# Expert-output combine in the second scan pass redistributed over ScalarE, GpSimd and VectorE, C-weight prescale moved to ScalarE, and the wait for the expert stores moved into the second pass

A Trainium2 kernel in raw Bass, reviewed for correctness before it was run.

## The reference

~~~python
import numpy as np
import jax
import jax.numpy as jnp
def _softmax(x, axis=-1):
    return jax.nn.softmax(x, axis=axis)
def _gelu(x):
    return jax.nn.gelu(x, approximate=True)
def _silu(x):
    return jax.nn.silu(x)
def _sigmoid(x):
    return jax.nn.sigmoid(x)
def _layernorm(x, axis=-1, eps=1e-05):
    m = jnp.mean(x, axis=axis, keepdims=True)
    v = jnp.var(x, axis=axis, keepdims=True)
    return (x - m) / jnp.sqrt(v + eps)
def _scatter_add(tgt, idx, src, axis=0):
    return tgt.at[idx].add(src)
def _segment_sum(src, seg, n):
    return jax.ops.segment_sum(src, seg, n)
kernel_name = 'mk_prb_d1_jaxref_r4_b363d1'
def setup_inputs(seed: int=0):
    np.random.seed(seed)
    _w = jnp.asarray
    def _L0_attn_setup():
        import jax, jax.numpy as jnp
        import numpy as np
        BSZ, L, D, N = (2, 512, 256, 16)
        key = jax.random.key(seed)
        ks = jax.random.split(key, 6)
        x = jax.random.normal(ks[0], (BSZ, L, D), dtype=jnp.float32)
        A = -0.5 - 0.5 * jax.random.uniform(ks[1], (D, N), dtype=jnp.float32)
        s = 1.0 / np.sqrt(D)
        W_delta = jax.random.normal(ks[2], (D, D), dtype=jnp.float32) * s
        delta_bias = jnp.zeros((D,), dtype=jnp.float32)
        W_B = jax.random.normal(ks[3], (D * N, D), dtype=jnp.float32) * s
        W_C = jax.random.normal(ks[4], (D * N, D), dtype=jnp.float32) * s
        return {'x': x, 'A': A, 'W_delta': W_delta, 'delta_bias': delta_bias, 'W_B': W_B, 'W_C': W_C}
    _L0_attn_in = _L0_attn_setup()
    def _L0_ffn_setup():
        import jax, jax.numpy as jnp
        import numpy as np
        E = 8
        K = 2
        D = 256
        P = 1024
        key = jax.random.key(seed)
        ks = jax.random.split(key, 8)
        s = lambda fan_in: 1.0 / np.sqrt(fan_in)
        x = jax.random.normal(ks[0], (2, 512, D), dtype=jnp.float32)
        W1 = jax.random.normal(ks[1], (E, D, P), dtype=jnp.float32) * s(D)
        b1 = jax.random.normal(ks[2], (E, P), dtype=jnp.float32) * 0.01
        W2 = jax.random.normal(ks[3], (E, P, D), dtype=jnp.float32) * s(P)
        b2 = jax.random.normal(ks[4], (E, D), dtype=jnp.float32) * 0.01
        Wr = jax.random.normal(ks[5], (D, E), dtype=jnp.float32) * s(D)
        br = jax.random.normal(ks[6], (E,), dtype=jnp.float32) * 0.01
        return {'x': x, 'W1': W1, 'b1': b1, 'W2': W2, 'b2': b2, 'Wr': Wr, 'br': br}
    _L0_ffn_in = _L0_ffn_setup()
    _d = {'L0_attn_x': _L0_attn_in['x'], 'L0_attn_A': _L0_attn_in['A'], 'L0_attn_W_delta': _L0_attn_in['W_delta'], 'L0_attn_delta_bias': _L0_attn_in['delta_bias'], 'L0_attn_W_B': _L0_attn_in['W_B'], 'L0_attn_W_C': _L0_attn_in['W_C'], 'L0_ffn_W1': _L0_ffn_in['W1'], 'L0_ffn_b1': _L0_ffn_in['b1'], 'L0_ffn_W2': _L0_ffn_in['W2'], 'L0_ffn_b2': _L0_ffn_in['b2'], 'L0_ffn_Wr': _L0_ffn_in['Wr'], 'L0_ffn_br': _L0_ffn_in['br']}
    _x0 = _d['L0_attn_x']
    _d['L0_attn_x'] = jax.random.normal(jax.random.fold_in(jax.random.key(seed), 1), (2, 2048, 256), dtype=_x0.dtype)
    del _x0
    return _d
def reference(L0_attn_x, L0_attn_A, L0_attn_W_delta, L0_attn_delta_bias, L0_attn_W_B, L0_attn_W_C, L0_ffn_W1, L0_ffn_b1, L0_ffn_W2, L0_ffn_b2, L0_ffn_Wr, L0_ffn_br):
    def _L0_attn_ref(x, A, W_delta, delta_bias, W_B, W_C):
        import jax, jax.numpy as jnp
        import numpy as np
        BSZ, L, D, N = (2, 512, 256, 16)
        B_, L_, D_ = x.shape
        N_ = A.shape[1]
        delta = jax.nn.softplus(jnp.einsum('bld,ed->ble', x, W_delta) + delta_bias)
        B_sel = jnp.einsum('bld,ed->ble', x, W_B).reshape(B_, L_, D_, N_)
        C_sel = jnp.einsum('bld,ed->ble', x, W_C).reshape(B_, L_, D_, N_)
        def step(h, inp):
            x_t, delta_t, B_t, C_t = inp
            dA = delta_t[..., None] * A
            A_bar = jnp.exp(dA)
            B_bar = (A_bar - 1.0) / A * B_t
            h = A_bar * h + B_bar * x_t[..., None]
            y_t = jnp.sum(h * C_t, axis=-1)
            return (h, y_t)
        h0 = jnp.zeros((B_, D_, N_), dtype=x.dtype)
        seq = (jnp.moveaxis(x, 1, 0), jnp.moveaxis(delta, 1, 0), jnp.moveaxis(B_sel, 1, 0), jnp.moveaxis(C_sel, 1, 0))
        _, ys = jax.lax.scan(step, h0, seq)
        return jnp.moveaxis(ys, 0, 1)
    def _L0_ffn_ref(x, W1, b1, W2, b2, Wr, br):
        import jax, jax.numpy as jnp
        import numpy as np
        E = 8
        K = 2
        D = 256
        P = 1024
        B, S, _ = x.shape
        xf = x.reshape(B * S, D)
        scores = xf @ Wr + br
        _, top_idx = jax.lax.top_k(scores, K)
        mask = jax.nn.one_hot(top_idx, E, dtype=scores.dtype).sum(-2) > 0
        router_weights = jax.nn.softmax(jnp.where(mask, scores, -jnp.inf), axis=-1)
        h = jax.nn.gelu(jnp.einsum('td,edp->etp', xf, W1) + b1[:, None, :])
        y = jnp.einsum('etp,epd->etd', h, W2) + b2[:, None, :]
        out = jnp.einsum('te,etd->td', router_weights, y)
        return out.reshape(B, S, D)
    x = L0_attn_x
    xn = _layernorm(x, axis=-1)
    x = x + _L0_attn_ref(xn, L0_attn_A, L0_attn_W_delta, L0_attn_delta_bias, L0_attn_W_B, L0_attn_W_C) + _L0_ffn_ref(xn, L0_ffn_W1, L0_ffn_b1, L0_ffn_W2, L0_ffn_b2, L0_ffn_Wr, L0_ffn_br)
    return x
_drawn_inputs = setup_inputs
def setup_inputs(seed=0):
    import zlib
    import numpy as np
    out = dict(_drawn_inputs(seed))
    spreads = {'L0_attn_delta_bias': (0.0, 0.1)}
    factors = {'L0_ffn_b1': 38.052, 'L0_ffn_b2': 25.632, 'L0_ffn_br': 5.714}
    for name, (base, spread) in spreads.items():
        noise = np.random.default_rng([zlib.crc32(name.encode()), seed]).standard_normal(out[name].shape)
        drawn = base * np.exp(spread * noise) if base else spread * noise
        out[name] = jnp.asarray(drawn.astype(out[name].dtype))
    for name, factor in factors.items():
        out[name] = (out[name] * factor).astype(out[name].dtype)
    return out
~~~

## The kernel before

This version passed the check below.

Parts that the change does not touch are left out, as marked.

~~~python
from contextlib import ExitStack
import concourse.bass as bass
import concourse.mybir as mybir
from concourse.alu_op_type import AluOpType as ALU
F32 = mybir.dt.float32
F16 = mybir.dt.float16
I32 = mybir.dt.int32
U32 = mybir.dt.uint32
ACT = mybir.ActivationFunctionType
AX = mybir.AxisListType
P = 128
B, L, D = 2, 2048, 256
T = B * L
N = 16
E = 8
F = 1024
KC = D // P
FC = F // P
NT = T // P
CH = 512
CT = CH // P
NCH = T // CH
RCH = L // CH
EPS = 1e-5
WSCALE = 64.0
BT = 256
BS = BT // P
NBLK = 2 * T // BT + E - 1
NSLOT = NBLK * BT
MAXB = T // BT
BIG = 3.0e38
TILES = KC * N
PIECE = 1024
NPIECE = 4
class Chain:
    def __init__(self, eng, sem):
        self.eng, self.sem, self.n = eng, sem, 0
    def run(self, ins):
        self.n += 1
        ins.then_inc(self.sem, 1)
        self.eng.wait_ge(self.sem, self.n)
def project_z(nc, keep, out, c, done):
    for hf in range(KC):
        k = 0
        for kc in range(KC):
            for a, b in ((0, 0), (0, 1), (1, 0)):
                k += 1
                ins = nc.tensor.matmul(out[hf][:], keep["Wd"][:, a, kc, hf * P:(hf + 1) * P],
                                       keep["xT"][:, bass.ds(c, 1), b, kc, :].squeeze(1),
                                       start=(k == 1), stop=(k == 3 * KC))
    ins.then_inc(done, 1)
def softplus_parts(nc, act, keep, src, z_ready, z_count, chain, chain_at, taken, ln_done):
    act.wait_ge(z_ready, z_count)
    for hf in range(KC):
        bias = keep["dbias"][:, hf:hf + 1]
        nc.scalar.activation(keep["zt"][:, hf], src[hf][:], ACT.Abs, scale=1.0 / WSCALE, bias=bias).then_inc(chain, 1)
        ins = nc.scalar.activation(keep["rel"][:, hf], src[hf][:], ACT.Relu, scale=1.0 / WSCALE, bias=bias)
        if taken is not None:
            ins.then_inc(taken, 1)
    act.wait_ge(chain, chain_at + KC)
    nc.scalar.activation(keep["zt"][:], keep["zt"][:], ACT.Exp, scale=-1.0).then_inc(chain, 1)
    act.wait_ge(chain, chain_at + (KC + 1))
    nc.scalar.activation(keep["zt"][:], keep["zt"][:], ACT.Ln, bias=1.0).then_inc(ln_done, 1)
def prologue(nc, io, keep, banks, ctx):
    def sb(name, shape, dt):
        return ctx.enter_context(nc.sbuf_tensor(name, shape, dt))
    def sem(name):
        return ctx.enter_context(nc.semaphore(name))
    GN = 2
    GW = GN * D
    NG = N // GN
# ... lines 72 to 87 left out
    ones = sb("ones", [P, P], F16)
    tri = sb("tri", [P, P], F16)
    rev = sb("rev", [P, E], F32)
    thr = sb("thr", [P, MAXB], F32)
    blk = sb("blk", [P, NBLK], F32)
    one_r = sb("one_r", [P, NT * E], F32)
    wscale = sb("wscale", [P, 1], F32)
    zero = keep["yall"][:, NCH - 1, 0, 0:D]
    rel, zt, dcur = keep["rel"], keep["zt"], keep["dcur"]
    small_in = sem("small_in")
    wgrp_in = [sem("wgrp_in0"), sem("wgrp_in1")]
    XP = 4
    x_in = [sem(f"x_in{k}") for k in range(XP)]
# ... lines 101 to 103 left out
    b_lo = sem("b_lo")
    c_hi = sem("c_hi")
    c_lo = sem("c_lo")
    wd_hi = sem("wd_hi")
# ... lines 108 to 129 left out
    WB = keep["WB"][:].rearrange("p h c n d -> p h c (n d)")
    WC = keep["WC"][:].rearrange("p h c n d -> p h c (n d)")
# ... lines 132 to 137 left out
    M = sb("M", [P, E, NT], F32)
# ... lines 139 to 156 left out
    def _(sp):
# ... lines 158 to 165 left out
        with sp.Fori(0, NG // 2) as i:
            for par in range(2):
                sp.wait_ge(b_lo, i * 2 + (par + 1))
                sp.wait_ge(c_lo, i * 2 + (par + 1))
                at = i * (2 * GW) + par * GW
                sp.dma_start(stB[:, par], wb_v[:, :, bass.ds(at, GW)]).then_inc(wgrp_in[par], 16)
                sp.dma_start(stC[:, par], wc_v[:, :, bass.ds(at, GW)]).then_inc(wgrp_in[par], 16)
        sp.wait_ge(zero_set, 1)
        sp.dma_start(io["xs"].rearrange("(p r) d -> p r d", p=P),
                     zero.bitcast(F16).unsqueeze(1).broadcast_to([P, NSLOT // P, 2 * D])).then_inc(keep["zeros_out"], 16)
    @block.gpsimd
    def _(pool):
        pool.sem_inc(c_lo, 2)
        nc.gpsimd.memset(zero, 0.0).then_inc(zero_set, 1)
        nc.gpsimd.memset(ident[:], 0.0)
        nc.gpsimd.memset(tri[:], 1.0)
        nc.gpsimd.memset(ones[:], 1.0)
        nc.gpsimd.memset(wscale[:], WSCALE)
        nc.gpsimd.memset(one_r[:], 1.0).then_inc(consts, 1)
        pool.wait_ge(consts, 1)
        nc.gpsimd.affine_select(out=ident[:], in_=ident[:], compare_op=ALU.not_equal, fill=1.0, base=0,
                                pattern=[[-1, P]], channel_multiplier=1)
        nc.gpsimd.affine_select(out=tri[:], in_=tri[:], compare_op=ALU.is_gt, fill=0.0, base=0,
                                pattern=[[1, P]], channel_multiplier=-1)
        nc.gpsimd.iota(rev[:], pattern=[[-1, E]], base=E, channel_multiplier=0,
                       allow_small_or_imprecise_dtypes=True)
        nc.gpsimd.iota(thr[:], pattern=[[BT, MAXB]], base=0, channel_multiplier=0,
                       allow_small_or_imprecise_dtypes=True)
        nc.gpsimd.iota(blk[:], pattern=[[1, NBLK]], base=0, channel_multiplier=0,
                       allow_small_or_imprecise_dtypes=True).then_inc(consts, 1)
        pool.wait_ge(consts, 2)
        nc.gpsimd.tensor_copy(ident16[:], ident[:]).then_inc(consts, 1)
        with pool.Fori(0, NG // 2) as i:
            for par in range(2):
                pool.wait_ge(c_hi, i * 2 + (par + 1))
                nc.gpsimd.tensor_tensor(stC[:, par], stC[:, par],
                                        wscale[:].unsqueeze(2).broadcast_to(list(stC[:, par].shape)),
                                        ALU.mult).then_inc(c_scaled, 1)
                pool.wait_ge(c_scaled, i * 2 + (par + 1))
                at = i * (2 * GW) + par * GW
                nc.gpsimd.tensor_tensor(WC[:, 1, :, bass.ds(at, GW)], stC[:, par], WC[:, 0, :, bass.ds(at, GW)],
                                        ALU.subtract).then_inc(c_lo, 1)
        pool.wait_ge(ln_ready, 1)
        nc.gpsimd.tensor_tensor(dcur[:, 0], rel[:, 0], zt[:, 0], ALU.add).then_inc(delta_ready, 1)
        pool.wait_ge(delta_ready, 1)
    @block.scalar
    def _(act):
        act.wait_ge(small_in, 80)
        nc.scalar.activation(stWd[:], stWd[:], ACT.Copy, scale=WSCALE).then_inc(act_chain, 1)
        nc.scalar.activation(stWr[:], stWr[:], ACT.Copy, scale=WSCALE).then_inc(act_chain, 1)
        act.wait_ge(act_chain, 2)
        nc.scalar.activation(Wd[:, 0], stWd[:], ACT.Copy).then_inc(wd_hi, 1)
        nc.scalar.activation(Wr[:, 0], stWr[:], ACT.Copy).then_inc(wd_hi, 1)
        act.wait_ge(var_ready, 1)
        nc.scalar.activation(va[:], vb[:], ACT.Sqrt).then_inc(std_ready, 1)
        def weight_group(i, par):
            at = i * (2 * GW) + par * GW
            act.wait_ge(wgrp_in[par], i * 32 + 32)
            nc.scalar.activation(WB[:, 0, :, bass.ds(at, GW)], stB[:, par], ACT.Copy, scale=WSCALE).then_inc(b_hi, 1)
            nc.scalar.activation(WC[:, 0, :, bass.ds(at, GW)], stC[:, par], ACT.Copy, scale=WSCALE).then_inc(c_hi, 1)
        act.sem_inc(xt_done[0], 2)
        with act.Fori(0, NCH // 2) as i:
            for par in range(2):
                act.wait_ge(xn_ready, i * 2 + (par + 1))
                nc.scalar.activation(row_at(0, i, par), xcur[:, par], ACT.Copy).then_inc(row_hi, 1)
            for par in range(2):
                weight_group(i, par)
            for par in range(2):
                act.wait_ge(xt_ready, i * (2 * KC) + (par * KC + 1))
                nc.scalar.activation(xt_at(slice(0, 2), 0, i, par), turned_parts(par, 0), ACT.Copy).then_inc(xt_done[0], 1)
        softplus_parts(nc, act, keep, banks[4:6], z_ready, 1, z_chain, 0, None, ln_ready)
        act.wait_ge(gap_ready, 1)
        nc.scalar.activation(keep["w"][:, 1, :], keep["w"][:, 0, :], ACT.Exp).then_inc(gap_exp, 1)
    @block.vector
    def _(dve):
# ... lines 241 to 273 left out
        with dve.Fori(0, NCH // 2) as i:
            for par in range(2):
                dve.wait_ge(row_lo, i * 2 + (par + 1))
                for q in range(CT):
                    t = i * (2 * CT) + (par * CT + q)
                    ins = v.tensor_scalar(xcur[:, par, q, :], xall[:, bass.ds(t, 1), :].rearrange("p a b -> p (a b)"),
                                          mean[:, bass.ds(t, 1)], rstd[:, bass.ds(t, 1)],
                                          ALU.subtract, ALU.mult)
                ins.then_inc(xn_ready, 1)
            for par in range(2):
                dve.wait_ge(row_hi, i * 2 + (par + 1))
                v.tensor_tensor(row_at(1, i, par), xcur[:, par], row_at(0, i, par), ALU.subtract).then_inc(row_lo, 1)
            for par in range(2):
                at = i * (2 * GW) + par * GW
                dve.wait_ge(b_hi, i * 2 + (par + 1))
                v.scalar_tensor_tensor(WB[:, 1, :, bass.ds(at, GW)], stB[:, par], WSCALE, WB[:, 0, :, bass.ds(at, GW)],
                                       ALU.mult, ALU.subtract).then_inc(b_lo, 1)
            for par in range(2):
                dve.wait_ge(xt_ready, i * (2 * KC) + (par * KC + 2))
                v.tensor_scalar(xt_at(slice(0, 2), 1, i, par), turned_parts(par, 1), 1.0, None,
                                ALU.mult).then_inc(xt_done[1], 1)
        dve.wait_ge(sc_ready, NCH)
        dve.wait_ge(consts, 2)
# ... lines 297 to 344 left out
    def _(pe):
# ... lines 346 to 348 left out
        with pe.Fori(0, NCH // 2) as i:
            for par in range(2):
                pe.wait_ge(row_lo, i * 2 + (par + 1 + 2))
                for done in xt_done:
                    pe.wait_ge(done, i * 2 + (par + 1))
                for kc in range(KC):
                    for b in range(2):
                        for q in range(CT):
                            t = bass.ds(i * (2 * CT) + (par * CT + q), 1)
                            ins = nc.tensor.transpose(turned_parts(par, kc)[:, b, q * P:(q + 1) * P],
                                                      rows[:, t, b, kc * P:(kc + 1) * P].squeeze(1), ident16[:])
                    ins.then_inc(xt_ready, 1)
            for par in range(2):
                for done in xt_done:
                    pe.wait_ge(done, i * 2 + (par + 1 + 2))
                for q in range(CT):
                    n = 0
                    for kc in range(KC):
                        for a, b in ((0, 0), (0, 1), (1, 0), (1, 1)):
                            n += 1
                            ins = mm(banks[6][:, bass.ds(i * (2 * CT * E) + (par * CT + q) * E, E)],
                                     xt_at(a, kc, i, par, q * P, P), Wr[:, b, kc, :],
                                     start=(n == 1), stop=(n == 4 * KC))
                ins.then_inc(sc_ready, 1)
        project_z(nc, keep, banks[4:6], 0, z_ready)
        pe.wait_ge(cnt_ready, 1)
        mm(banks[7][:, 0:E], tri[:], rowc[:], start=True, stop=True)
        mm(banks[7][:, E:2 * E], ones[:], rowc[:], start=True, stop=True).then_inc(cnt_sum, 1)
def scan_phase(nc, io, keep, banks, ctx, row):
    split_weights, combine = row == 0, row == 1
    def sb(name, shape, dt):
        return ctx.enter_context(nc.sbuf_tensor(f"{name}_{row}", shape, dt))
    def sem(name):
        return ctx.enter_context(nc.semaphore(f"{name}_{row}"))
    AR = 4
# ... lines 384 to 408 left out
    U_CR, UX_CR, H_CR, HC_CR, ACC_CR, ST_CR, D_CR = 2, 1, AR, 2, 1, AR, 1
    ACCS = TILES - KC
    Z_AT, Z_LOG, D_NEXT, D_HERE = 3, 6, 20, 2
# ... lines 412 to 420 left out
    if combine:
        gat = xT[:, 0:RCH].rearrange("p a b c d -> p (a b c d)").bitcast(F32).rearrange(
            "p (g q k d) -> p g q k d", g=2, q=CT, k=2)
        ycur = sb("ycur", [P, 2, KC, CH], F32)
        xres = sb("xres", [P, 2, CT, D], F32)
        ob = sb("ob", [P, 2, CT, D], F32)
        sidx = sb("sidx", [P, 2, 2, CT], U32)
        ycur_done = sem("ycur_done")
        idx_done = sem("idx_done")
        turned = sem("turned")
        gathered = [sem("gathered0"), sem("gathered1")]
        xres_in = [sem("xres_in0"), sem("xres_in1")]
        o_ready = sem("o_ready")
        closing_ready = sem("closing_ready")
        o_step = sem("o_step")
        out_sent = [sem("out_sent0"), sem("out_sent1")]
    STEPS = 2 * CT
    def tile(s):
        return s // N, s % N
    def chunk(t, c):
        return t[:, bass.ds(c + row * RCH, 1)].squeeze(1)
    def group_chunk(c, g, last):
        return NCH - 1 if last and g == 0 else c + 3 * g
    def group_at(c, g, last):
        return c * 2 + (1 - g if last else g)
    def group_tiles(c, g, last):
        return bass.ds(group_chunk(c, g, last) * CT, CT)
    def chunks(eng, body):
        if combine:
            with eng.Fori(0, RCH - 1) as c:
                body(c, False)
            body(RCH - 1, True)
        else:
            with eng.Fori(0, RCH) as c:
                body(c, False)
    def add_x(eng, ops, c, g, last, done):
        eng.wait_ge(xres_in[g], c * 16 + 16)
        eng.wait_ge(o_step, group_at(c, g, last) * STEPS + 2 * STEPS)
        ops.tensor_tensor(ob[:, g], ob[:, g], xres[:, g], ALU.add).then_inc(done, 1)
    PIECES = E * NPIECE // RCH
    EPC = E // RCH
    STRIDE = 3
    def store_piece(sp, c, k):
        ex = c * EPC + k // NPIECE
        sp.wait_ge(p_lo, c * PIECES + (k + 1 + 2))
        sp.dma_start(io["wsplit"][bass.ds(ex, 1), :, k % NPIECE, :, :].rearrange("a p h f -> p (a h) f"),
                     whl[:, k % 2]).then_inc(piece_out[k % 2], 16)
    block = ctx.enter_context(nc.Block())
    @block.sync
    def _(sp):
        if split_weights:
            with sp.Fori(0, RCH) as c:
                for k in range(PIECES):
# ... lines 474 to 477 left out
                    if pc < KC:
                        src = io["W1"][bass.ds(ex, 1), pc * P:(pc + 1) * P, :].rearrange("a p f -> p (a f)")
                        sp.dma_start(wst[:, par, :], src).then_inc(piece_in[par], 16)
                    else:
                        fc = (pc - KC) * (FC // 2)
                        src = io["W2"][bass.ds(ex, 1), fc * P:(fc + FC // 2) * P, :]\
# ... lines 484 to 490 left out
        def body(c, last):
            order = (1, 0) if last else (0, 1)
            for g in order:
                sp.wait_ge(o_ready, c * 2 + (g + 1))
                sp.dma_start(xres[:, g], io["x_tok"][:, group_tiles(c, g, last), :]).then_inc(xres_in[g], 16)
            for g in order:
                if last and g == 0:
                    sp.wait_ge(closing_ready, 1)
                else:
                    sp.wait_ge(o_ready, group_at(c, g, last) + 3)
                sp.dma_start(io["out_tok"][:, group_tiles(c, g, last), :], ob[:, g]).then_inc(out_sent[g], 16)
        if combine:
            chunks(sp, body)
            for g in range(2):
                sp.wait_ge(out_sent[g], (RCH + 1) * 16)
    @block.scalar
    def _(act):
# ... lines 508 to 511 left out
        def save_state(c, s):
            act.wait_ge(h_done, c * TILES + (s + 1 + H_CR))
            nc.scalar.activation(state[:, s:s + 1], hb[:, s % AR, CH - 1:CH], ACT.Copy).then_inc(state_saved, 1)
        def body(c, last):
            for s in range(TILES):
# ... lines 517 to 520 left out
                nc.scalar.activation(aexp[:, s % AR], dcur[:, hf, :], ACT.Exp,
                                     scale=A[:, hf, n:n + 1]).then_inc(a_ready, 1)
                if s >= 3:
                    save_state(c, s - 3)
                if s == Z_LOG and not last:
                    act.wait_ge(delta_done, c * 2 + 2)
                    softplus_parts(nc, act, keep, Ops, z_ready, c + 1, z_chain, c * (KC + 1), z_taken, ln_done)
                if split_weights and s % STRIDE == 1 and s // STRIDE < PIECES:
                    k = s // STRIDE
                    par = k % 2
                    act.wait_ge(piece_in[par], (c * (PIECES // 2) + (k // 2 + 1)) * 16)
                    nc.scalar.activation(wst[:, par, :], wst[:, par, :], ACT.Copy, scale=WSCALE).then_inc(p_scaled, 1)
                    act.wait_ge(piece_out[par], (c * (PIECES // 2) + (k // 2 + 1)) * 16)
                    act.wait_ge(p_scaled, c * PIECES + (k + 1))
                    nc.scalar.activation(whl[:, par, 0, :], wst[:, par, :], ACT.Copy).then_inc(p_hi, 1)
                if combine and s in (5, 19) and not (last and s == 5):
                    take_y(c, s // 19, last)
            for s in range(TILES - 3, TILES):
                save_state(c, s)
            if last:
                take_y(c, 0, last)
        def take_y(c, g, last):
            act.wait_ge(acc_done, (c + (1 if last and g == 0 else 0)) * ACCS + 1)
            act.wait_ge(turned, group_at(c, g, last) + 1)
            nc.scalar.activation(ycur[:, g], yall[:, bass.ds(group_chunk(c, g, last), 1)].squeeze(1), ACT.Copy,
                                 scale=1.0 / (WSCALE * WSCALE)).then_inc(ycur_done, 1)
        chunks(act, body)
    @block.gpsimd
    def _(pool):
        pool.sem_inc(ux_done, UX_CR)
# ... lines 551 to 553 left out
            pool.sem_inc(piece_out[0], 16)
            pool.sem_inc(piece_out[1], 16)
            pool.wait_ge(keep["zeros_out"], 16)
        if combine:
            pool.sem_inc(out_sent[0], 16)
            pool.sem_inc(out_sent[1], 16)
            pool.sem_inc(o_ready, 2)
        def body(c, last, scatter=()):
            pool.wait_ge(ux_done, c * TILES + 1)
            nc.gpsimd.tensor_tensor(x32[:], chunk(xT, c)[:, 0], chunk(xT, c)[:, 1], ALU.add).then_inc(x32_done, 1)
            pool.wait_ge(x32_done, c + 1)
            if combine:
                pool.wait_ge(o_ready, c * 2 + 2)
                for g in range(2):
                    ins = nc.gpsimd.tensor_copy(sidx[:, g], keep["slot"][:, :, group_tiles(c, g, last)])
                ins.then_inc(idx_done, 1)
                pool.wait_ge(idx_done, c + 1)
            for s in range(TILES):
                hf, n = tile(s)
                pool.wait_ge(u_done, c * TILES + (s + 1 + U_CR))
                pool.wait_ge(h_done, c * TILES + (s + AR - 1))
                nc.gpsimd.tensor_tensor(uxb[:, s % 2], ub[:, s % 2], x32[:, hf], ALU.mult).then_inc(ux_done, 1)
                if s == D_HERE:
                    pool.wait_ge(a_ready, c * TILES + 1)
                    nc.gpsimd.tensor_tensor(dcur[:, 1], rel[:, 1], zt[:, 1], ALU.add).then_inc(delta_done, 1)
                if s == D_NEXT and not last:
                    pool.wait_ge(a_ready, c * TILES + N)
                    pool.wait_ge(ln_done, c + 1)
                    nc.gpsimd.tensor_tensor(dcur[:, 0], rel[:, 0], zt[:, 0], ALU.add).then_inc(delta_done, 1)
                if split_weights and s % STRIDE == 2 and s // STRIDE < PIECES:
                    k = s // STRIDE
                    par = k % 2
                    pool.wait_ge(p_hi, c * PIECES + (k + 1))
                    nc.gpsimd.tensor_tensor(whl[:, par, 1, :], wst[:, par, :], whl[:, par, 0, :],
                                            ALU.subtract).then_inc(p_lo, 1)
                for i, k in scatter[s // 2:s // 2 + 1] if s % 2 == 0 else ():
                    nc.gpsimd.indirect_dma_start(
                        out=io["xs"], out_offset=bass.IndirectOffsetOnAxis(keep["slot"][:, k, i:i + 1], 0),
                        in_=keep["rows"][:, i].rearrange("p a d -> p (a d)"), in_offset=None).then_inc(keep["scattered"], 16)
                if combine and s == 19 and not last:
                    add_x(pool, nc.gpsimd, c, 0, last, o_ready)
                if combine and s == 31:
                    add_x(pool, nc.gpsimd, c, 1, last, o_ready)
                if combine and s < 4 * CT:
                    g, q, k = s // (2 * CT), s % (2 * CT) // 2, s % 2
                    nc.gpsimd.indirect_dma_start(
                        out=gat[:, g, q, k, :], out_offset=None, in_=io["ys"],
                        in_offset=bass.IndirectOffsetOnAxis(sidx[:, g, k, q:q + 1], 0)).then_inc(gathered[g], 16)
        if split_weights:
            todo = [(i, k) for i in range(NT) for k in range(2)]
            for c in range(RCH):
                body(c, False, todo[c * len(todo) // RCH:(c + 1) * len(todo) // RCH])
            pool.wait_ge(keep["scattered"], len(todo) * 16)
        else:
            chunks(pool, body)
    @block.vector
    def _(dve):
        v = nc.vector
        dve.sem_inc(u_done, U_CR)
        dve.sem_inc(h_done, H_CR)
        dve.sem_inc(hc_done, HC_CR)
        dve.sem_inc(acc_done, ACC_CR)
        if combine:
            dve.sem_inc(o_step, STEPS)
        v.memset(state[:], 0.0)
        def u_op(c, s):
            dve.wait_ge(a_ready, c * TILES + (s + 1))
            dve.wait_ge(B_ready, c * TILES + (s + 1))
            v.scalar_tensor_tensor(ub[:, s % 2], aexp[:, s % AR], -1.0, Bps[s % 2][:], ALU.add,
                                   ALU.mult).then_inc(u_done, 1)
        def scan_op(c, s):
            dve.wait_ge(ux_done, c * TILES + (s + 1 + UX_CR))
            dve.wait_ge(state_saved, c * TILES + (s + 1))
            v.tensor_tensor_scan(hb[:, s % AR], aexp[:, s % AR], uxb[:, s % 2], state[:, s:s + 1],
                                 ALU.mult, ALU.add).then_inc(h_done, 1)
        def hc_op(c, s):
            hf, n = tile(s)
            dve.wait_ge(C_ready, c * TILES + (s + 1))
            dve.wait_ge(h_done, c * TILES + (s + 1 + H_CR))
            dst = Yps[hf][:] if n == 0 else hcb[:, s % 2]
            v.scalar_tensor_tensor(dst, hb[:, s % AR], keep["rA"][:, hf, n:n + 1], Cps[s % 2][:], ALU.mult,
                                   ALU.mult).then_inc(hc_done, 1)
        def acc_op(c, s):
            hf, n = tile(s)
            if n == 0:
                return
            dve.wait_ge(hc_done, c * TILES + (s + 1 + HC_CR))
            dve.wait_ge(acc_done, c * ACCS + (hf * (N - 1) + n - 1 + ACC_CR))
            dst = chunk(yall, c)[:, hf] if n == N - 1 else Yps[hf][:]
            v.tensor_tensor(dst, Yps[hf][:], hcb[:, s % 2], ALU.add).then_inc(acc_done, 1)
        def out_op(c, g, k, last):
            q = k % CT
            at = group_at(c, g, last)
            tok = bass.ds(group_chunk(c, g, last) * CT + q, 1)
            if k < CT:
                if k == 0:
                    dve.wait_ge(gathered[g], c * (2 * CT * 16) + 2 * CT * 16)
                    dve.wait_ge(out_sent[g], c * 16 + 16)
                    dve.wait_ge(turned, at + 3)
                v.scalar_tensor_tensor(ob[:, g, q], gat[:, g, q, 0], keep["w"][:, 0, tok],
                                       Ops[q // 2][:, q % 2 * D:(q % 2 + 1) * D], ALU.mult, ALU.add).then_inc(o_step, 1)
            elif k < STEPS:
                dve.wait_ge(o_step, at * STEPS + (q + 1 + STEPS))
                v.scalar_tensor_tensor(ob[:, g, q], gat[:, g, q, 1], keep["w"][:, 1, tok], ob[:, g, q],
                                       ALU.mult, ALU.add).then_inc(o_step, 1)
            else:
                add_x(dve, v, c, g, last, closing_ready)
        def body(c, last):
            for s in range(TILES):
                u_op(c, s)
                if s >= 1:
                    scan_op(c, s - 1)
                if s >= 2:
                    acc_op(c, s - 2)
                if s >= 1:
                    hc_op(c, s - 1)
                if combine and not last and 10 <= s < 10 + STEPS:
                    out_op(c, 0, s - 10, last)
                if combine and 22 <= s < 22 + STEPS:
                    out_op(c, 1, s - 22, last)
            scan_op(c, TILES - 1)
            acc_op(c, TILES - 2)
            hc_op(c, TILES - 1)
            acc_op(c, TILES - 1)
            if last:
                for k in range(STEPS + 1):
                    out_op(c, 0, k, last)
        chunks(dve, body)
    @block.tensor
    def _(pe):
        mm = nc.tensor.matmul
        if combine:
            pe.sem_inc(turned, 2)
        def project(bank, W, c, s, done):
            hf, n = tile(s)
            k = 0
            for kc in range(KC):
                for a, b in ((0, 0), (0, 1), (1, 0)):
                    k += 1
                    ins = mm(bank[:], W[:, a, kc, n, hf * P:(hf + 1) * P], chunk(xT, c)[:, b, kc, :],
                             start=(k == 1), stop=(k == 3 * KC))
            ins.then_inc(done, 1)
        def project_c(c, s):
            pe.wait_ge(hc_done, c * TILES + (s + 1))
            project(Cps[s % 2], WC, c, s, C_ready)
        def turn(c, g, last):
            pe.wait_ge(ycur_done, group_at(c, g, last) + 1)
            pe.wait_ge(o_step, group_at(c, g, last) * STEPS + CT)
            pe.wait_ge(z_taken, (c + (0 if last else 1)) * KC + KC)
            for q in range(CT):
                for hf in range(KC):
                    col = q % 2 * D + hf * P
                    ins = nc.tensor.transpose(Ops[q // 2][:, col:col + P], ycur[:, g, hf, q * P:(q + 1) * P],
                                              keep["ident"][:])
            ins.then_inc(turned, 1)
        def body(c, last):
            for s in range(TILES):
                pe.wait_ge(u_done, c * TILES + (s + 1))
                project(Bps[s % 2], WB, c, s, B_ready)
                if s >= 1:
                    project_c(c, s - 1)
                if s == Z_AT and not last:
                    if combine:
                        pe.wait_ge(o_step, c * (2 * STEPS) + CT)
                    pe.wait_ge(z_taken, c * KC + KC)
                    project_z(nc, keep, Ops, c + (row * RCH + 1), z_ready)
                if combine and s == 8 and not last:
                    turn(c, 0, last)
                if combine and s == 21:
                    turn(c, 1, last)
            project_c(c, TILES - 1)
            if last:
                turn(c, 0, last)
        chunks(pe, body)
def expert_phase(nc, io, keep, banks, ctx):
    def sb(name, shape, dt):
        return ctx.enter_context(nc.sbuf_tensor(name, shape, dt))
    def sem(name):
        return ctx.enter_context(nc.semaphore(name))
# ... lines 733 to 740 left out
    h32 = sb("h32", [P, FC, BT], F32)
    yo = sb("yo", [P, 2, BS, D], F32)
    Hps, Tps, Yps = banks[0:4], banks[4:6], banks[6:8]
    w1_in = [sem("w1_in0"), sem("w1_in1")]
    w2_in = [sem("w2_in0"), sem("w2_in1")]
    xb_in = [sem("xb_in0"), sem("xb_in1")]
    y_out = [sem("y_out0"), sem("y_out1")]
    T_done = sem("T_done")
    H_done = sem("H_done")
    Y_done = sem("Y_done")
    xbt_done = sem("xbt_done")
    gelu_done = sem("gelu_done")
    hhi_done = sem("hhi_done")
    hlo_done = sem("hlo_done")
    y_taken = sem("y_taken")
    PAIRS = FC // 2
    xs_v = io["xs"].rearrange("(b s p) d -> p b s d", s=BS, p=P)
    ys_v = io["ys"].rearrange("(b s p) d -> p b s d", s=BS, p=P)
    block = ctx.enter_context(nc.Block())
    @block.sync
    def _(sp):
# ... lines 762 to 771 left out
        def store(b, par):
            sp.wait_ge(y_taken, b + (1 + 2))
            sp.dma_start(ys_v[:, bass.ds(b, 1)].rearrange("p b s d -> p (b s) d"), yo[:, par]).then_inc(y_out[par], 16)
        sp.sem_inc(y_out[0], 16)
        sp.sem_inc(y_out[1], 16)
# ... lines 777 to 789 left out
        load_w1(NBLK - 2, 1)
        load_slots(NBLK - 1, 0)
        store(NBLK - 5, 0)
        load_w1(NBLK - 1, 0)
        for b in range(NBLK - 4, NBLK):
            store(b, b % 2)
        sp.wait_ge(y_out[0], (NBLK // 2 + 2) * 16)
        sp.wait_ge(y_out[1], (NBLK // 2 + 1) * 16)
    @block.gpsimd
    def _(pool):
        def load(b, par):
            ex = pool.value_load(keep["eblk"][0:1, bass.ds(b, 1)], min_val=0, max_val=E - 1)
            pool.wait_ge(y_taken, b + 1)
            pool.dma_start(w2[:, par].rearrange("p c h f d -> p c h (f d)"),
                           io["wsplit"][bass.ds(ex, 1), :, KC:NPIECE].rearrange("a p c h f -> p (a c) h f"))\
                .then_inc(w2_in[par], 16)
            pool.dma_start(b2[:, par], io["b2"][bass.ds(ex, 1), :].broadcast_to([P, D])).then_inc(w2_in[par], 16)
        pool.wait_ge(w1_in[0], 32)
        with pool.Fori(0, NBLK // 2) as i:
# ... lines 809 to 812 left out
    def _(pe):
# ... lines 814 to 816 left out
        pe.sem_inc(Y_done, 2)
        def turn(b, par, half):
            pe.wait_ge(xb_in[par], half * 16 + 16)
            pe.wait_ge(xbt_done, b + 1)
            for a in range(2):
                for kc in range(KC):
                    for s in range(BS):
                        ins = nc.tensor.transpose(Tps[par][:].bitcast(F16)[:, bass.ds(((a * KC + kc) * BS + s) * P, P)],
                                                  xb[:, par, s, bass.ds((a * KC + kc) * P, P)], keep["ident16"][:])
            ins.then_inc(T_done, 1)
        def hidden(b, par, half):
            pe.wait_ge(xbt_done, b + 1 + 2)
            pe.wait_ge(w1_in[par], half * 32 + 32)
            for fc in range(FC):
                if fc % 2 == 0:
# ... lines 832 to 838 left out
                if fc % 2 == 1:
                    ins.then_inc(H_done, 1)
        def down(b, par, half):
            pe.wait_ge(w2_in[par], half * 32 + 32)
            pe.wait_ge(y_taken, b + 1)
            pe.wait_ge(hlo_done, b * 2 + 2 + 4)
            for s in range(BS):
                k = 0
                for fc in range(FC):
                    for a, c in ((0, 0), (0, 1), (1, 0)):
                        k += 1
                        ins = mm(Yps[par][:, s * D:(s + 1) * D], hs[:, par, a, fc, s * P:(s + 1) * P],
                                 w2[:, par, fc // (FC // 2), c, fc % (FC // 2), :],
                                 start=(k == 1), stop=(k == 3 * FC))
            ins.then_inc(Y_done, 1)
        turn(0, 0, 0)
        hidden(0, 0, 0)
# ... lines 856 to 870 left out
    def _(act):
        act.sem_inc(gelu_done, 2 * FC)
        act.sem_inc(xbt_done, 2)
        def take_x(b, par):
            act.wait_ge(T_done, b + 1 + 2)
            act.wait_ge(H_done, b * PAIRS + PAIRS)
            nc.scalar.activation(xbt[:, par].rearrange("p a c s -> p (a c s)"), Tps[par][:].bitcast(F16),
                                 ACT.Copy).then_inc(xbt_done, 1)
        def gelus(b, par, half):
            act.wait_ge(w1_in[par], half * 32 + 32)
            for fc in range(FC):
                if fc % 2 == 0:
# ... lines 883 to 885 left out
                nc.scalar.activation(h32[:, fc, :], Hps[fc // 2][:, fc % 2 * BT:(fc % 2 + 1) * BT],
                                     ACT.Gelu_apprx_tanh, bias=b1[:, par, fc:fc + 1],
                                     scale=1.0 / WSCALE).then_inc(gelu_done, 1)
        take_x(0, 0)
        with act.Fori(0, NBLK // 2) as i:
# ... lines 891 to 896 left out
    def _(dve):
# ... lines 898 to 900 left out
        def split_h(b, par):
            dve.wait_ge(Y_done, b + 1)
            for q in range(2):
# ... lines 904 to 907 left out
                v.tensor_tensor(hs[:, par, 1, fs, :], h32[:, fs, :], hs[:, par, 0, fs, :],
                                ALU.subtract).then_inc(hlo_done, 1)
        def take_y(b, par, half):
            dve.wait_ge(Y_done, b + 1 + 2)
            dve.wait_ge(y_out[par], half * 16 + 16)
            v.scalar_tensor_tensor(yo[:, par], Yps[par][:].rearrange("p (s d) -> p s d", d=D), 1.0 / WSCALE,
                                   b2[:, par].unsqueeze(1).broadcast_to([P, BS, D]), ALU.mult,
                                   ALU.add).then_inc(y_taken, 1)
        split_h(0, 0)
        with dve.Fori(0, NBLK // 2 - 1) as i:
# ... lines 918 to 926 left out
def program(nc, io):
    io["xs"] = nc.dram_tensor("xs", [NSLOT, 2 * D], F16).ap()
    io["ys"] = nc.dram_tensor("ys", [NSLOT, D], F32).ap()
    io["wsplit"] = nc.dram_tensor("wsplit", [E, P, NPIECE, 2, PIECE], F16).ap()
    io["x_tok"] = io["x"].rearrange("b (i p) d -> p (b i) d", p=P)
    io["out_tok"] = io["out"].rearrange("b (i p) d -> p (b i) d", p=P)
    with ExitStack() as ctx:
        keep = {}
        def kp(name, shape, dt):
            keep[name] = ctx.enter_context(nc.sbuf_tensor(f"k_{name}", shape, dt))
# ... lines 937 to 947 left out
        kp("ident", [P, P], F32)
        kp("ident16", [P, P], F16)
        kp("w", [P, 2, NT], F32)
        kp("slot", [P, 2, NT], U32)
        kp("eblk", [P, NBLK], I32)
        keep["scattered"] = ctx.enter_context(nc.semaphore("scattered"))
        keep["zeros_out"] = ctx.enter_context(nc.semaphore("zeros_out"))
        banks = [ctx.enter_context(nc.psum_tensor(f"bank{i}", [P, 512], F32)) for i in range(8)]
        with ExitStack() as rows_ctx:
            keep["x"] = rows_ctx.enter_context(nc.sbuf_tensor("xrows", [P, NT, D], F32))
            keep["rows"] = keep["x"][:].bitcast(F16).rearrange("p t (a d) -> p t a d", a=2)
            with ExitStack() as c1:
                prologue(nc, io, keep, banks, c1)
# ... lines 961 to 966 left out
def kernel(**inputs):
# ... lines 968 to 987 left out
    io = {k: nc.dram_tensor(f"in_{k}", v.shape, mybir.dt.from_np(v.dtype), kind="ExternalInput").ap()
          for k, v in arrays.items()}
    io["out"] = nc.dram_tensor("out", (B, L, D), F32, kind="ExternalOutput").ap()
# ... lines 991 to 994 left out
~~~

## The change

The change takes load off VectorE in the second scan pass. ScalarE now scales the gathered expert rows in place by their router weights, GpSimd adds the two rows and the residual, and VectorE adds only the transposed scan output from PSUM, in two instructions per group. In the prologue the multiply of the C weights by 64 moves from GpSimd to ScalarE, so GpSimd does only the low-part subtract. The wait for the last expert stores moves from the end of the expert phase to the one consumer of `ys`, so the second pass can start while those stores finish.

~~~diff
--- before.py
+++ after.py
@@ -90,9 +90,8 @@
     rev = sb("rev", [P, E], F32)
     thr = sb("thr", [P, MAXB], F32)
     blk = sb("blk", [P, NBLK], F32)
     one_r = sb("one_r", [P, NT * E], F32)
-    wscale = sb("wscale", [P, 1], F32)
     zero = keep["yall"][:, NCH - 1, 0, 0:D]
     rel, zt, dcur = keep["rel"], keep["zt"], keep["dcur"]
     small_in = sem("small_in")
     wgrp_in = [sem("wgrp_in0"), sem("wgrp_in1")]
@@ -179,9 +178,8 @@
         nc.gpsimd.memset(zero, 0.0).then_inc(zero_set, 1)
         nc.gpsimd.memset(ident[:], 0.0)
         nc.gpsimd.memset(tri[:], 1.0)
         nc.gpsimd.memset(ones[:], 1.0)
-        nc.gpsimd.memset(wscale[:], WSCALE)
         nc.gpsimd.memset(one_r[:], 1.0).then_inc(consts, 1)
         pool.wait_ge(consts, 1)
         nc.gpsimd.affine_select(out=ident[:], in_=ident[:], compare_op=ALU.not_equal, fill=1.0, base=0,
                                 pattern=[[-1, P]], channel_multiplier=1)
@@ -197,12 +195,8 @@
         nc.gpsimd.tensor_copy(ident16[:], ident[:]).then_inc(consts, 1)
         with pool.Fori(0, NG // 2) as i:
             for par in range(2):
                 pool.wait_ge(c_hi, i * 2 + (par + 1))
-                nc.gpsimd.tensor_tensor(stC[:, par], stC[:, par],
-                                        wscale[:].unsqueeze(2).broadcast_to(list(stC[:, par].shape)),
-                                        ALU.mult).then_inc(c_scaled, 1)
-                pool.wait_ge(c_scaled, i * 2 + (par + 1))
                 at = i * (2 * GW) + par * GW
                 nc.gpsimd.tensor_tensor(WC[:, 1, :, bass.ds(at, GW)], stC[:, par], WC[:, 0, :, bass.ds(at, GW)],
                                         ALU.subtract).then_inc(c_lo, 1)
         pool.wait_ge(ln_ready, 1)
@@ -220,10 +214,12 @@
         nc.scalar.activation(va[:], vb[:], ACT.Sqrt).then_inc(std_ready, 1)
         def weight_group(i, par):
             at = i * (2 * GW) + par * GW
             act.wait_ge(wgrp_in[par], i * 32 + 32)
+            nc.scalar.activation(stC[:, par], stC[:, par], ACT.Copy, scale=WSCALE).then_inc(c_scaled, 1)
             nc.scalar.activation(WB[:, 0, :, bass.ds(at, GW)], stB[:, par], ACT.Copy, scale=WSCALE).then_inc(b_hi, 1)
-            nc.scalar.activation(WC[:, 0, :, bass.ds(at, GW)], stC[:, par], ACT.Copy, scale=WSCALE).then_inc(c_hi, 1)
+            act.wait_ge(c_scaled, i * 2 + (par + 1))
+            nc.scalar.activation(WC[:, 0, :, bass.ds(at, GW)], stC[:, par], ACT.Copy).then_inc(c_hi, 1)
         act.sem_inc(xt_done[0], 2)
         with act.Fori(0, NCH // 2) as i:
             for par in range(2):
                 act.wait_ge(xn_ready, i * 2 + (par + 1))
@@ -429,13 +425,14 @@
         idx_done = sem("idx_done")
         turned = sem("turned")
         gathered = [sem("gathered0"), sem("gathered1")]
         xres_in = [sem("xres_in0"), sem("xres_in1")]
+        weighted = [sem("weighted0"), sem("weighted1")]
+        experts_added = [sem("experts_added0"), sem("experts_added1")]
+        x_added = [sem("x_added0"), sem("x_added1")]
         o_ready = sem("o_ready")
-        closing_ready = sem("closing_ready")
-        o_step = sem("o_step")
         out_sent = [sem("out_sent0"), sem("out_sent1")]
-    STEPS = 2 * CT
+    GATHER_AT, WEIGH_AT, ADD_AT, TURN_AT, CLOSE_AT = (0, 8), (10, 19), (15, 24), (8, 22), (19, 28)
     def tile(s):
         return s // N, s % N
     def chunk(t, c):
         return t[:, bass.ds(c + row * RCH, 1)].squeeze(1)
@@ -452,12 +449,8 @@
             body(RCH - 1, True)
         else:
             with eng.Fori(0, RCH) as c:
                 body(c, False)
-    def add_x(eng, ops, c, g, last, done):
-        eng.wait_ge(xres_in[g], c * 16 + 16)
-        eng.wait_ge(o_step, group_at(c, g, last) * STEPS + 2 * STEPS)
-        ops.tensor_tensor(ob[:, g], ob[:, g], xres[:, g], ALU.add).then_inc(done, 1)
     PIECES = E * NPIECE // RCH
     EPC = E // RCH
     STRIDE = 3
     def store_piece(sp, c, k):
@@ -493,12 +486,9 @@
             for g in order:
                 sp.wait_ge(o_ready, c * 2 + (g + 1))
                 sp.dma_start(xres[:, g], io["x_tok"][:, group_tiles(c, g, last), :]).then_inc(xres_in[g], 16)
             for g in order:
-                if last and g == 0:
-                    sp.wait_ge(closing_ready, 1)
-                else:
-                    sp.wait_ge(o_ready, group_at(c, g, last) + 3)
+                sp.wait_ge(o_ready, group_at(c, g, last) + 3)
                 sp.dma_start(io["out_tok"][:, group_tiles(c, g, last), :], ob[:, g]).then_inc(out_sent[g], 16)
         if combine:
             chunks(sp, body)
             for g in range(2):
@@ -534,12 +524,23 @@
                     act.wait_ge(p_scaled, c * PIECES + (k + 1))
                     nc.scalar.activation(whl[:, par, 0, :], wst[:, par, :], ACT.Copy).then_inc(p_hi, 1)
                 if combine and s in (5, 19) and not (last and s == 5):
                     take_y(c, s // 19, last)
+                for g in range(2) if combine else ():
+                    if WEIGH_AT[g] <= s < WEIGH_AT[g] + CT:
+                        weigh(c, g, s - WEIGH_AT[g], last)
             for s in range(TILES - 3, TILES):
                 save_state(c, s)
             if last:
                 take_y(c, 0, last)
+        def weigh(c, g, q, last):
+            tok = bass.ds(group_chunk(c, g, last) * CT + q, 1)
+            if q == 0:
+                act.wait_ge(gathered[g], c * (2 * CT * 16) + 2 * CT * 16)
+            for k in range(2):
+                ins = nc.scalar.activation(gat[:, g, q, k], gat[:, g, q, k], ACT.Copy, scale=keep["w"][:, k, tok])
+            if q == CT - 1:
+                ins.then_inc(weighted[g], 1)
         def take_y(c, g, last):
             act.wait_ge(acc_done, (c + (1 if last and g == 0 else 0)) * ACCS + 1)
             act.wait_ge(turned, group_at(c, g, last) + 1)
             nc.scalar.activation(ycur[:, g], yall[:, bass.ds(group_chunk(c, g, last), 1)].squeeze(1), ACT.Copy,
@@ -556,15 +557,15 @@
             pool.wait_ge(keep["zeros_out"], 16)
         if combine:
             pool.sem_inc(out_sent[0], 16)
             pool.sem_inc(out_sent[1], 16)
-            pool.sem_inc(o_ready, 2)
+            for k in range(2):
+                pool.wait_ge(keep["y_out"][k], (NBLK // 2 + 2 - k) * 16)
         def body(c, last, scatter=()):
             pool.wait_ge(ux_done, c * TILES + 1)
             nc.gpsimd.tensor_tensor(x32[:], chunk(xT, c)[:, 0], chunk(xT, c)[:, 1], ALU.add).then_inc(x32_done, 1)
             pool.wait_ge(x32_done, c + 1)
             if combine:
-                pool.wait_ge(o_ready, c * 2 + 2)
                 for g in range(2):
                     ins = nc.gpsimd.tensor_copy(sidx[:, g], keep["slot"][:, :, group_tiles(c, g, last)])
                 ins.then_inc(idx_done, 1)
                 pool.wait_ge(idx_done, c + 1)
@@ -589,12 +590,18 @@
                 for i, k in scatter[s // 2:s // 2 + 1] if s % 2 == 0 else ():
                     nc.gpsimd.indirect_dma_start(
                         out=io["xs"], out_offset=bass.IndirectOffsetOnAxis(keep["slot"][:, k, i:i + 1], 0),
                         in_=keep["rows"][:, i].rearrange("p a d -> p (a d)"), in_offset=None).then_inc(keep["scattered"], 16)
-                if combine and s == 19 and not last:
-                    add_x(pool, nc.gpsimd, c, 0, last, o_ready)
-                if combine and s == 31:
-                    add_x(pool, nc.gpsimd, c, 1, last, o_ready)
+                for g in range(2) if combine else ():
+                    if s == ADD_AT[g]:
+                        pool.wait_ge(weighted[g], c + 1)
+                        pool.wait_ge(out_sent[g], c * 16 + 16)
+                        nc.gpsimd.tensor_tensor(ob[:, g], gat[:, g, :, 0], gat[:, g, :, 1],
+                                                ALU.add).then_inc(experts_added[g], 1)
+                    if s == ADD_AT[g] + 2:
+                        pool.wait_ge(experts_added[g], c + 1)
+                        pool.wait_ge(xres_in[g], c * 16 + 16)
+                        nc.gpsimd.tensor_tensor(ob[:, g], ob[:, g], xres[:, g], ALU.add).then_inc(x_added[g], 1)
                 if combine and s < 4 * CT:
                     g, q, k = s // (2 * CT), s % (2 * CT) // 2, s % 2
                     nc.gpsimd.indirect_dma_start(
                         out=gat[:, g, q, k, :], out_offset=None, in_=io["ys"],
@@ -613,9 +620,9 @@
         dve.sem_inc(h_done, H_CR)
         dve.sem_inc(hc_done, HC_CR)
         dve.sem_inc(acc_done, ACC_CR)
         if combine:
-            dve.sem_inc(o_step, STEPS)
+            dve.sem_inc(o_ready, 2)
         v.memset(state[:], 0.0)
         def u_op(c, s):
             dve.wait_ge(a_ready, c * TILES + (s + 1))
             dve.wait_ge(B_ready, c * TILES + (s + 1))
@@ -640,25 +647,16 @@
             dve.wait_ge(hc_done, c * TILES + (s + 1 + HC_CR))
             dve.wait_ge(acc_done, c * ACCS + (hf * (N - 1) + n - 1 + ACC_CR))
             dst = chunk(yall, c)[:, hf] if n == N - 1 else Yps[hf][:]
             v.tensor_tensor(dst, Yps[hf][:], hcb[:, s % 2], ALU.add).then_inc(acc_done, 1)
-        def out_op(c, g, k, last):
-            q = k % CT
-            at = group_at(c, g, last)
-            tok = bass.ds(group_chunk(c, g, last) * CT + q, 1)
-            if k < CT:
-                if k == 0:
-                    dve.wait_ge(gathered[g], c * (2 * CT * 16) + 2 * CT * 16)
-                    dve.wait_ge(out_sent[g], c * 16 + 16)
-                    dve.wait_ge(turned, at + 3)
-                v.scalar_tensor_tensor(ob[:, g, q], gat[:, g, q, 0], keep["w"][:, 0, tok],
-                                       Ops[q // 2][:, q % 2 * D:(q % 2 + 1) * D], ALU.mult, ALU.add).then_inc(o_step, 1)
-            elif k < STEPS:
-                dve.wait_ge(o_step, at * STEPS + (q + 1 + STEPS))
-                v.scalar_tensor_tensor(ob[:, g, q], gat[:, g, q, 1], keep["w"][:, 1, tok], ob[:, g, q],
-                                       ALU.mult, ALU.add).then_inc(o_step, 1)
-            else:
-                add_x(dve, v, c, g, last, closing_ready)
+        def close_op(c, g, half, last):
+            if half == 0:
+                dve.wait_ge(x_added[g], c + 1)
+                dve.wait_ge(turned, group_at(c, g, last) + 3)
+            ins = v.tensor_tensor(ob[:, g, half * 2:half * 2 + 2], ob[:, g, half * 2:half * 2 + 2],
+                                  Ops[half][:].rearrange("p (q d) -> p q d", q=2), ALU.add)
+            if half == 1:
+                ins.then_inc(o_ready, 1)
         def body(c, last):
             for s in range(TILES):
                 u_op(c, s)
                 if s >= 1:
@@ -666,19 +664,18 @@
                 if s >= 2:
                     acc_op(c, s - 2)
                 if s >= 1:
                     hc_op(c, s - 1)
-                if combine and not last and 10 <= s < 10 + STEPS:
-                    out_op(c, 0, s - 10, last)
-                if combine and 22 <= s < 22 + STEPS:
-                    out_op(c, 1, s - 22, last)
+                for g in range(2) if combine else ():
+                    if CLOSE_AT[g] <= s < CLOSE_AT[g] + 2 and not (last and g == 0):
+                        close_op(c, g, s - CLOSE_AT[g], last)
             scan_op(c, TILES - 1)
             acc_op(c, TILES - 2)
             hc_op(c, TILES - 1)
             acc_op(c, TILES - 1)
             if last:
-                for k in range(STEPS + 1):
-                    out_op(c, 0, k, last)
+                for half in range(2):
+                    close_op(c, 0, half, last)
         chunks(dve, body)
     @block.tensor
     def _(pe):
         mm = nc.tensor.matmul
@@ -697,9 +694,9 @@
             pe.wait_ge(hc_done, c * TILES + (s + 1))
             project(Cps[s % 2], WC, c, s, C_ready)
         def turn(c, g, last):
             pe.wait_ge(ycur_done, group_at(c, g, last) + 1)
-            pe.wait_ge(o_step, group_at(c, g, last) * STEPS + CT)
+            pe.wait_ge(o_ready, group_at(c, g, last) + 2)
             pe.wait_ge(z_taken, (c + (0 if last else 1)) * KC + KC)
             for q in range(CT):
                 for hf in range(KC):
                     col = q % 2 * D + hf * P
@@ -713,14 +710,14 @@
                 if s >= 1:
                     project_c(c, s - 1)
                 if s == Z_AT and not last:
                     if combine:
-                        pe.wait_ge(o_step, c * (2 * STEPS) + CT)
+                        pe.wait_ge(o_ready, c * 2 + 2)
                     pe.wait_ge(z_taken, c * KC + KC)
                     project_z(nc, keep, Ops, c + (row * RCH + 1), z_ready)
-                if combine and s == 8 and not last:
+                if combine and s == TURN_AT[0] and not last:
                     turn(c, 0, last)
-                if combine and s == 21:
+                if combine and s == TURN_AT[1]:
                     turn(c, 1, last)
             project_c(c, TILES - 1)
             if last:
                 turn(c, 0, last)
@@ -743,9 +740,9 @@
     Hps, Tps, Yps = banks[0:4], banks[4:6], banks[6:8]
     w1_in = [sem("w1_in0"), sem("w1_in1")]
     w2_in = [sem("w2_in0"), sem("w2_in1")]
     xb_in = [sem("xb_in0"), sem("xb_in1")]
-    y_out = [sem("y_out0"), sem("y_out1")]
+    y_out = keep["y_out"]
     T_done = sem("T_done")
     H_done = sem("H_done")
     Y_done = sem("Y_done")
     xbt_done = sem("xbt_done")
@@ -792,10 +789,8 @@
         store(NBLK - 5, 0)
         load_w1(NBLK - 1, 0)
         for b in range(NBLK - 4, NBLK):
             store(b, b % 2)
-        sp.wait_ge(y_out[0], (NBLK // 2 + 2) * 16)
-        sp.wait_ge(y_out[1], (NBLK // 2 + 1) * 16)
     @block.gpsimd
     def _(pool):
         def load(b, par):
             ex = pool.value_load(keep["eblk"][0:1, bass.ds(b, 1)], min_val=0, max_val=E - 1)
@@ -950,8 +945,9 @@
         kp("w", [P, 2, NT], F32)
         kp("slot", [P, 2, NT], U32)
         kp("eblk", [P, NBLK], I32)
         keep["scattered"] = ctx.enter_context(nc.semaphore("scattered"))
+        keep["y_out"] = [ctx.enter_context(nc.semaphore(f"y_out{k}")) for k in range(2)]
         keep["zeros_out"] = ctx.enter_context(nc.semaphore("zeros_out"))
         banks = [ctx.enter_context(nc.psum_tensor(f"bank{i}", [P, 512], F32)) for i in range(8)]
         with ExitStack() as rows_ctx:
             keep["x"] = rows_ctx.enter_context(nc.sbuf_tensor("xrows", [P, NT, D], F32))
~~~

## The check

The check is the build for the chip, then a run in the instruction-level simulator with its race detector on. The run must end, and the outputs must be finite and agree with the reference within bounds. The ways it can end:

A. it passes
B. a data race: two accesses to the same memory (SBUF, PSUM or DRAM) that nothing orders, a PSUM bank conflict among them
C. a semaphore race: a wait that different increments can meet, or an increment or clear that is not ordered with a wait and can change what the wait sees
D. deadlock or hang: instructions wait on each other for ever, whether the build finds the cycle, the simulator stops, or the run times out
E. NaN or inf turns up in an output or on the way
F. wrong values: finite, but they differ from the reference by more than the check allows
G. a read of memory that was never written or still holds another tile's data, or an access out of bounds
H. the build refuses the kernel: no space, an operand or instruction that the hardware rules do not allow, or a check of the builder such as low-precision accumulation
I. the chip stops the program with an error

## The review, before the run

**Reuse of `yo` (least trusted).** SyncE no longer waits for `y_out` before the expert block ends, so the last stores may still read `yo` while row 1 runs. Only GpSimd waits, so addresses, or an order behind GpSimd's wait, must keep the two apart.
- Expert phase, sizes inferred from the indexing: `w2` and `hs` 16 KB each, `xb` and `xbt` 4 KB each, `b2` 2 KB. `h32` then spans about 42 to 50 KB and `yo` 50 to 54 KB.
- Row 1: `aexp` 8, `ub` 4, `uxb` 4, `hb` 8, `hcb` 4, `x32` 4, then `ycur`, `xres`, `ob` 8 each. That is about 56.3 KB from what should be the same base.
- `yo` lies inside `ob`, which GpSimd writes first, after its `y_out` waits. This rests on hidden allocations and stacked placement.

**`ys` and `y_out`.** Only the GpSimd gathers read `ys`, after waits of (19+2)*16 and (19+1)*16. Even blocks: 20 stores plus the initial credit make 21. Odd blocks: 19 plus 1 make 20. The semaphores now live in the outer context.

**`gat`.**
- Each group gets eight gathers of 16, and ScalarE waits for `c * 128 + 128`.
- ScalarE executes in order, so the increment on `q == CT - 1` covers all eight scalings. GpSimd waits `weighted[g] >= c + 1`.
- GpSimd waits `experts_added[g]` two tiles after its add, so the next trip's gathers cannot overwrite rows still being read.

**`sidx`.** The old `o_ready` wait before its rewrite is gone. GpSimd has by then passed both `weighted` waits (tiles 15 and 24), which imply that all 16 gathers landed. Safe.

**`ob` and `xres`.**
- The first add waits `out_sent[g] >= c*16+16`: initial credit 16 plus c stores.
- The second add waits `experts_added` and `xres_in`.
- VectorE waits `x_added`, and the store waits `o_ready >= group_at + 3`.
- The `xres[g]` reload at trip c needs 2c-1 closes (g=0) or 2c closes (g=1). Either includes that group's previous close, hence GpSimd's read.

**`o_ready`.** It starts at 2, and VectorE adds one per close. The order is 0,1 for trips 0 to 2. On the last trip g=1 closes at tile 29 and g=0 after the loop, which matches `group_at` 6 and 7. The last stores wait for 9 and 10, and 2+8=10.

**PSUM `Ops`.**
- `turn` waits `group_at + 2`, so every earlier close has finished reading.
- `project_z` waits `c*2+2`, so both closes of the previous trip are done.
- `z_taken` still keeps ScalarE's reads ahead of `turn`.
- VectorE reads after `turned >= group_at + 3`. No bank conflict found.

**`ycur` on the last trip.** `turned >= 7` alone does not cover turn 5. The `acc_done` wait does: the final accumulations of trip 2 follow `close_op(2,1)`, which waited for `turned >= 8`.

**Deadlock.**
- ScalarE tile 10 needs gathers from GpSimd tiles 0 to 7. GpSimd tile 15 needs ScalarE tile 13.
- ScalarE tile 19 needs gathers up to GpSimd tile 15. GpSimd tile 24 needs ScalarE tile 22.
- VectorE closes at tiles 19 and 28 need GpSimd tiles 17 and 26, and TensorE turns at 8 and 22.
- The turn at 22 needs VectorE's close at tile 20, and TensorE has already issued B(22) and C(21). All edges point backwards.

**Prologue.** ScalarE scales `stC` in place, waits its own `c_scaled`, then writes the high half. `c_hi` therefore orders both results before GpSimd's subtract. SyncE reloads `stC` only after `c_lo`. Four trips of two groups match NG=8.

**Operands and numerics.** `Copy` takes a dynamic [P,1] fp32 scale. The Trainium skill's ScalarE: Activation LUTs page says ACTIVATE accepts per-partition scale pointers; the builder's acceptance of a register-held offset there is a small risk. VectorE's add has one PSUM input, and its shapes agree at [128,2,256]. Scaling by 64 is exact, and only the fp32 summation order changes.

Chances: A 82, B 7, C 2, D 2, E 1, F 2, G 1, H 3, I 0.

Forecast: A.

## The result

The version passed the check.

## Why

The pass fits the orderings that the printed code gives. No earlier try and no run with a part left out is shown, so every slip named below is not run.

**Late expert stores.** `NBLK` is 39, so parity 0 has 20 stores and parity 1 has 19. With one credit of 16 each, the totals are 21*16 and 20*16. GpSimd waits for exactly these with `(NBLK // 2 + 2 - k) * 16`, before any gather from `ys`. The semaphores moved to `keep["y_out"]`, so they outlive the expert phase. Left in that phase's context, they could have been released while stores were still adding to them.

The last stores also read `yo`, and in the printed code only GpSimd waits for them. ScalarE, VectorE and SyncE may write row 1 buffers earlier. By inferred sizes `yo` lies at about 50 to 54 KB, inside row 1's `ob` at about 48 to 56 KB, and `ob` is written first by GpSimd, after its `y_out` waits. Had `yo` been allocated first in its phase, `aexp`, which ScalarE writes without that wait, would probably have covered it. The allocation lines are partly left out, and the pass does not print addresses.

**`gat`.** Eight gathers of 16 per group and trip meet ScalarE's `c * (2 * CT * 16) + 2 * CT * 16`. GpSimd's add waits for `weighted[g]`, and GpSimd itself waits for `experts_added[g]` two tiles later. Because GpSimd also issues the next trip's gathers, rows still being read cannot be overwritten. The same `experts_added` wait orders the two GpSimd adds on `ob`.

**`Ops` in PSUM.** `o_ready` now counts whole closes, where `o_step` counted single steps. It starts at 2. `turn` waits for `group_at(c, g, last) + 2`, so on trips 0 to 2 group 1's transposes need group 0's close of the same trip. With `+ 1` they would have needed only the previous trip's closes, and TensorE could have written a bank that VectorE was reading. `close_op` in turn waits for `turned` at `group_at + 3`.

**Last trip.** Group 1 closes inside the tile loop and group 0 after it. `group_at` gives 6 and 7, the stores wait for 9 and 10, and 2 plus 8 closes is 10. This lets `closing_ready` disappear. The initial 2 also moved to VectorE, the engine that now makes all later increments.

**Turn position.** Group 0's second half closes in VectorE's tile 20, after `u_op(c, 20)` and `hc_op(c, 19)`. These need B(20) and C(19). TensorE issues both before its turn at tile 22. With the turn at 19, TensorE would have waited for that close before issuing B(20), which VectorE needs first: a deadlock.

**C weights.** ScalarE scales `stC`, waits on `c_scaled`, then writes `WC` high and increments `c_hi`. GpSimd's subtract waits for `c_hi`, and SyncE reloads `stC` after `c_lo`. Keeping `scale=WSCALE` on the second copy would have scaled the high part twice. The subtract would have put the difference into the low part, so the two parts would still have summed to about 64 times the weight, but the fp16 low part would have been about 63 times the scaled weight and the split would have lost most of its precision. Multiplying by 64 is exact here, so the split is unchanged.

**Not settled.** The real addresses, what the end of a block waits for, and whether the change is faster.

## On a chip

The pass says nothing about speed, and, although no race on `yo` was reported, the explanation that `ob` covers it and is written first behind GpSimd's `y_out` waits still rests on the inferred allocation. The final `y_out` and `gathered` waits ask for the full totals, which the Trainium skill's DMA: Bandwidth & Descriptors page says is the only count that means all data landed. No chip run is shown.

## The review in hindsight

The forecast was right. The deciding step was to follow the removed `y_out` waits to both consequences: who reads `ys`, and what may overwrite `yo` while its stores are in flight. The review counted 21 and 20 for the first and compared sizes for the second, and it said openly that the second rested on hidden allocations.

The last-trip argument for `ycur` was also good. It saw that `turned >= 7` is too weak alone and closed the gap through `acc_done`: the last accumulations of trip 2 follow `close_op(2,1)` in VectorE's order.

One omission: it wrote that `o_ready` "starts at 2" without noting that the initial increment moved from GpSimd to VectorE along with the later increments. With letter C among the choices, the owner of the credit deserved a line. The small risk it kept for a ScalarE scale with a register-held offset did not come true: the builder accepted it.

## What to carry to other kernels

When a DMA wait is moved later into another phase, check three things: the reader of the destination, the lifetime of the semaphore, and what may reuse the source buffer meanwhile. When one semaphore replaces another that counted finer steps, recompute every wait, including the reordered last trip, and note which engine gives the initial credit. When GpSimd reads what it wrote just before, look for a wait on the producer's semaphore: the Trainium skill's GPSIMD Engine Reference page says consecutive Pool instructions are no barrier between its cores.
